# A change to a kernel

A Trainium2 kernel in raw Bass. Each change is traced through the code before it is run; then its result is given, and at the end why.

## The inputs

From the reference program:

~~~python
kernel_name = 'mk_gnn_preln_d4_gnn_r16_ca5f5a'
~~~

The reference program's inputs, by name, type and shape:

~~~text
x: float32 [6250, 128]
src: int32 [206250]
dst: int32 [206250]
edge_attr_10: float32 [206250, 10]
edge_weight: float32 [206250]
L0_gnn_weight: float32 [128, 128]
L0_gnn_bias: float32 [128]
L0_gnn_gamma: float32 [128]
L0_gnn_beta: float32 [128]
L1_gnn_Wq: float32 [128, 128]
L1_gnn_bq: float32 [128]
L1_gnn_Wk: float32 [128, 128]
L1_gnn_bk: float32 [128]
L1_gnn_Wv: float32 [128, 128]
L1_gnn_bv: float32 [128]
L1_gnn_We: float32 [128, 10]
L1_gnn_Wskip: float32 [128, 128]
L1_gnn_bskip: float32 [128]
L1_gnn_gamma: float32 [128]
L1_gnn_beta: float32 [128]
L2_gnn_W: float32 [128, 128]
L2_gnn_b: float32 [128]
L3_gnn_W: float32 [128, 128]
L3_gnn_W_self: float32 [128, 128]
~~~

## The kernel

This version passes the check below. Parts that the changes do not touch are left out, as marked.

~~~python
from contextlib import ExitStack
import concourse.bass as bass
from concourse import mybir
f32, bf16, i32, i16 = mybir.dt.float32, mybir.dt.bfloat16, mybir.dt.int32, mybir.dt.int16
ALU = mybir.AluOpType
ACT = mybir.ActivationFunctionType
AX = mybir.AxisListType
ENG = mybir.EngineType
P = 128
CH = 16
GR = 4
AR = 8
TABLES = 8
MASKED = 1.0e30
NOTHING = 1.0e29
LN_EPS = BN_EPS = 1e-5
def gnn_kernel(nc, x, src, dst, ea, ew, w0, b0, g0, be0, wq, bq, wk, bk, wv, bv, we, wskip, bskip,
               g1, be1, w2, b2, w3, wself, out):
    N, F = x.shape
    E = src.shape[0]
    ED = ea.shape[1]
    assert F == P
    W = (N + P - 1) // P
    NP = W * P
    T = (E + P - 1) // P
    assert T % GR == 0
    GN = T // GR + W - 1
    PB = (GN * GR + P - 1) // P
    PC = PB * P
    GQ = PC // GR
    NCH = PC // CH
    assert NCH % 2 == 0
    X1 = 1 + ED
    FX = F + X1
    XP = 3 * X1
    XX = 3 * XP
    SCALE = float(F) ** -0.5
    FAR = 1 << 13
    assert FAR >= NP + P
    FULL = N // P
    REST = N - FULL * P
    BLK = [(b, min(4, W - b)) for b in range(0, W, 4)]
    NB = len(BLK)
    QB = [(b, min(3, W - b)) for b in range(0, W, 3)]
    NQ = len(QB)
    assert N % 2 == 0
    FW = N // 2
    FP = T + FW - 1
    NBK = (FP + 63) // 64
    FB = NBK // 2
    assert FB * P == FP and FP == NBK * 64
    FA = (FW + P - 1) // P
    J = 2 * W
    HB = 16
    NPL = NBK // 4
    NPRE = NBK - NPL
    PRE_CH = NPRE * 4
    PRE_N = PRE_CH * 4
    PRE_T = NPRE * NB
    HALVES = (NB + 1) // 2
    AK = W + 2
    def dram(name, shape, dt):
        return nc.dram_tensor(name, shape, dt).ap()
    W1 = W + 1
    ROWS = P * W1
    def by_partition(t):
        return t.rearrange("(p w) f -> p w f", p=P)
# ... lines 68 to 81 left out
    bw_d = dram("weighted_blocks", [NPRE, P, W * P], f32)
    sums_d = dram("attention_sums", [(W + AR) * P, FX], f32)
    agg_d = [dram(f"node_sums{l}", [AK * P, F], f32) for l in range(2)]
    ctx = ExitStack()
    with ctx:
        def sb(name, shape, dt=f32):
            return ctx.enter_context(nc.sbuf_tensor(name, shape, dt))
        def sem(name):
            return ctx.enter_context(nc.semaphore(name))
        X = sb("X", [P, W, F])
        NH = max(W * F, CH * FX + CH * P + GR * P + AR * FX)
        NR1 = max((3 * W * FX + 1) // 2, 5 * CH * P, 4 * PC, FB * 2 * P, (3 * W * P + 1) // 2, 2 * TABLES * 4 * P)
        hflat = sb("H", [P, NH])[:, :]
        H = hflat[:, 0:W * F].rearrange("p (w f) -> p w f", f=F)
        HT = sb("HT", [P, max(NP, 2 * P * ED + PC, 2 * PC, 3 * CH * P)])[:, :]
        accflat = sb("ACC", [P, max(W * FX, 2 * PC + FW + 1, 4 * PC, 3 * FP // 2)])[:, :]
        ACC = accflat[:, 0:W * FX].rearrange("p (w f) -> p w f", f=FX)
        r1 = sb("R1", [P, NR1])[:, :]
        R2 = sb("R2", [P, 2 * CH * P], f32)
        G = sb("G", [P, CH, FX])
# ... lines 102 to 127 left out
        WT = sb("WT", [P, 3, P])
        C = sb("C", [P, FX])
        VX = sb("VX", [P, X1])
        VXT = sb("VXT", [X1, P])
        xbias = sb("xbias", [X1, 1])
        r2b = R2[:, :].bitcast(bf16)
        def pairs(ap):
            return ap.rearrange("p (b e) -> p b e", e=P)
# ... lines 136 to 140 left out
        at = 2 * P * ED
# ... lines 142 to 144 left out
        ea_parts = ea_flat.rearrange("p (a j e) -> p j a e", j=3, a=X1)
        assert at + XP * P // 2 <= NH
        rows_srcf = pairs(HT[:, 2 * P * ED:2 * P * ED + PC])
        prep = sb("prep", [P, 4 * PB + 3 * (W - 1)])
# ... lines 149 to 162 left out
        at = P + 5
# ... lines 164 to 174 left out
        at = 0
# ... lines 176 to 182 left out
        at = (at + FA * FB + 1) // 2
# ... lines 184 to 194 left out
        w_first = R2[:, at:at + NBK]
        assert at + NBK <= 2 * CH * P
        fine_rows = r1[:, 0:FB * 2 * P].rearrange("p (b k e) -> p b k e", k=2, e=P)
        fine_dst, fine_src = fine_rows[:, :, 0, :], fine_rows[:, :, 1, :]
# ... lines 199 to 207 left out
        hot_v = r2b[:, 2 * P * HB:2 * P * HB + 2 * J * HB].rearrange("p (u g j q) -> p u g j q", u=2, g=HB // 2, j=J)
        assert 2 * (P + J) * HB <= 4 * CH * P
        ramp = G[:, :, :].rearrange("p j f -> p (j f)").bitcast(bf16)[:, 0:2 * P].rearrange("p (j q) -> p j q", q=2)
        adj = htb[:, 0:2 * W * P].rearrange("p (u w c) -> p u w c", u=2, w=W)
# ... lines 212 to 216 left out
        QT = accflat[:, 0:NP]
        QK = QT.rearrange("p (w n) -> p w n", n=P)
        QX3 = r1b[0:X1, 0:3 * NP].rearrange("p (i m) -> p i m", i=3)
        q_rem = l2[0:X1, 0:2 * 4 * P].rearrange("p (u m) -> p u m", u=2)
        at = 0
        GT = r1[:, at:at + 2 * GR * P].rearrange("p (u j e) -> p u j e", u=2, j=GR)
        at += 2 * GR * P
        GX = r1[0:XX, at:at + AR * GR * P // 2].bitcast(bf16).rearrange("p (u m) -> p u m", u=AR)
        at += AR * GR * P // 2
        masked = r1[:, at:at + 3 * GR * P].rearrange("p (k m) -> p k m", k=3)
        BEHIND = at + 3 * GR * P
        assert BEHIND <= NR1
        penalty = r2b[:, 2 * CH * P:4 * CH * P].rearrange("p (u j e) -> p u j e", u=2, j=CH)
        G_att = [G[:, :, :], hflat[:, 0:CH * FX].rearrange("p (j f) -> p j f", f=FX)]
        at = CH * FX
        locrow = hflat[:, at:at + CH * P].bitcast(bf16).rearrange("p (u m) -> p u m", u=2)
        at += CH * P
        ET = hflat[:, at:at + GR * P].rearrange("p (j n) -> p j n", n=P)
        at += GR * P
        sums = hflat[:, at:at + AR * FX].rearrange("p (j f) -> p j f", f=FX)
        assert at + AR * FX <= NH
        queries = R2[:, 0:AR * P].rearrange("p (j n) -> p j n", n=P)
        extras = [l2[0:XX, j * P // 2:(j + 1) * P // 2].bitcast(bf16) for j in range(AR)]
        winrow = R2[:, 0:PC // 2].bitcast(i16)
        EXT = r1[0:X1, 0:NP]
        FG = (FB + 3) // 4
        ew_rows = l2[:, 0:2 * 4 * P].rearrange("p (u j e) -> p u j e", u=2, j=4)
        w_parts = cols_pc[:, PC:PC + 3 * 2 * P].bitcast(bf16).rearrange("p (k m) -> p k m", k=3)
        at = FP + (NBK * W + 1) // 2
        w_rem = accflat[:, at:at + 4 * P]
        assert at + 4 * P <= accflat.shape[1] and PC + 6 * P <= cols_pc.shape[1]
        BW_load = [o[:, 0:NP] for o in (accflat, r1)]
        BW_here = hflat[:, 0:NP]
        at = NP
        by_node = r1[:, at:at + 3 * 4 * P].rearrange("p (u m) -> p u m", u=3)
        assert at + 3 * 4 * P <= NR1 and FP // 2 + J * HB // 2 <= cols_pc.shape[1] and 5 * J * HB <= 4 * CH * P
        hot_s2 = G[:, :, :].rearrange("p j f -> p (j f)")[:, 0:P * HB].bitcast(bf16).rearrange("p (u g j q) -> p u g j q", u=2, g=HB // 2, j=P)
        ramp2 = G[:, :, :].rearrange("p j f -> p (j f)")[:, P * HB:P * HB + P].bitcast(bf16).rearrange("p (j q) -> p j q", q=2)
        pieces = [r2b[:, k * J * HB:(k + 1) * J * HB] for k in range(5)] + [cols_pc.bitcast(bf16)[:, FP:FP + J * HB]]
        hot_w = [[o.rearrange("p (g j q) -> p g j q", g=HB // 2, j=J) for o in pieces[3 * u:3 * u + 3]] for u in range(2)]
        hot_v2 = l2[:, 0:J * HB // 2].bitcast(bf16).rearrange("p (g j q) -> p g j q", g=HB // 2, j=J)
        h_node = l2[:, J * HB // 2:J * HB // 2 + 2 * P].rearrange("p (u f) -> p u f", u=2)
        blocks = [X[:, :, :].rearrange("p w f -> p (w f)"), HT[:, 0:NP]]
        columns2 = cols_pc[:, 0:320].bitcast(bf16).rearrange("p (u k q) -> p u k q", u=2, k=5)
        at = 0
        pieces_a = []
        for _ in range(7):
            pieces_a.append(accflat[:, at:at + J * HB // 2].bitcast(bf16).rearrange("p (g j q) -> p g j q", g=HB // 2, j=J))
            at += J * HB // 2
        hot_wa, hot_va = [pieces_a[0:3], pieces_a[3:6]], pieces_a[6]
        ramp_a = accflat[:, at:at + P].bitcast(bf16).rearrange("p (j q) -> p j q", q=2)
        at += P
        columns_a = accflat[:, at:at + 320].bitcast(bf16).rearrange("p (u k q) -> p u k q", u=2, k=5)
        at += 320
        staged = [accflat[:, at:at + 8 * P]]
        assert at + 8 * P <= accflat.shape[1]
        at = BEHIND
        hot_sa = r1[:, at:at + P * HB].bitcast(bf16).rearrange("p (u g j q) -> p u g j q", u=2, g=HB // 2, j=P)
        at += P * HB
        staged += [r1[:, at + k * 8 * P:at + (k + 1) * 8 * P] for k in range(3)]
        assert at + 3 * 8 * P <= NR1 and 4 * J * HB == NP == W * F
        H3T = r1[:, 0:NP]
        AGT = hflat[:, 0:NP]
        unordered = sb("unordered", [P, 1], i32)
        psum = ctx.enter_context(nc.psum_tensor("psum", [P, 8, 512], f32))
        def bank4(b):
            return psum[:, b, :].rearrange("p (k f) -> p k f", f=P)
        def dep(s):
            return psum[:, s // 3, (s % 3) * FX:(s % 3 + 1) * FX]
        s_w = sem("weights_loaded")
        s_wt = sem("weights_transposed")
        s_wtc = sem("transposed_weights_copied")
        s_x = sem("x_loaded")
        s_iota = sem("iota_written")
        s_const = sem("constants_written")
        s_padd = sem("dst_table_filled")
        s_pad = sem("src_and_weight_tables_filled")
        s_pade = sem("attribute_table_filled")
        s_linb = sem("linear_src_and_weights_loaded")
        s_lin = sem("linear_edges_loaded")
        s_cmp = sem("orders_edges_boundaries_counted")
        s_cmps = sem("orders_starts_boundaries_summed")
        s_place = sem("places_known")
        s_vp = sem("counting_step")
        s_vp2 = sem("placing_step")
        s_fd = sem("fine_prep_operands_written")
        s_hs = sem("fine_prep_products")
        s_frow = sem("fine_rows_gathered")
        s_fval = sem("fine_rows_are_numbers")
        s_ft = sem("fine_rows_transposed")
        s_ftv = sem("fine_values_copied")
        s_fts = sem("fine_sources_copied")
        s_hinit = sem("first_node_sums_stored")
        s_hsplit = sem("rows_split")
        s_hhi = sem("high_parts_written")
        s_o1 = sem("pair_one_hots_written")
        s_bm = sem("adjacency_built")
        s_ev = sem("adjacency_copied")
        s_ast = [sem("adjacency_stored0"), sem("adjacency_stored1")]
        s_al = [sem(f"weighted_block_then_adjacency_loaded{k}") for k in range(3)]
        s_ag = sem("block_aggregated")
        s_zr = sem("block_parts_added")
# ... lines 319 to 381 left out
        s_nmo = sem("old_maximum_ready")
        s_min = sem("new_maximum_ready")
        s_exp = sem("exponentials_ready")
        s_c = sem("correction_ready")
# ... lines 386 to 390 left out
        s_hv = sem("value_one_hots_written")
        s_wo = sem("weighted_one_hots_written")
# ... lines 393 to 403 left out
        TAIL = T * P - E
        assert 0 < TAIL and 0 < REST
        def fills(t, fill, m, end):
            for r0, r1_, c0 in [(T - 1, T, (P - TAIL) * m)] + [(r, min(r + P, end), 0) for r in range(T, end, P)]:
                for c in range(c0, P * m, P):
                    n = min(P, P * m - c)
                    yield t[r0:r1_, c:c + n], fill[0:r1_ - r0, 0:n]
# ... lines 411 to 413 left out
        WEIGHTS = 16 * (7 + 1 + 9 + 3)
        DST_PADS, PADS, ATTR_PADS = 16 * (1 + len(dst_fills)), 16 * (2 + len(src_ew_fills)), 16 * (1 + len(attr_fills))
        def load_windows(eng, first, n):
            return nc.values_load_multi_w_load_instructions(
                win[0:1, bass.ds(first, n)], engines=[eng], min_val=0, max_val=W - 1,
                skip_runtime_bounds_check_because="a count of at most W - 1 boundaries")[1]
        def load_flag(eng):
            return nc.values_load_multi_w_load_instructions(
                unordered[0:1, 0:1], engines=[eng], min_val=0, max_val=P,
                skip_runtime_bounds_check_because="a count of partitions")[1][0]
        assert PC % CH == 0 and GN >= 2 * AR
        def slot(p):
            return G_att[p // CH % 2][:, p % CH, :]
        def load_places(first, n):
            return nc.values_load_multi_w_load_instructions(
                put[0:1, bass.ds(first, n)], engines=[ENG.SP], min_val=0, max_val=W + AR - 1,
                skip_runtime_bounds_check_because="a window's number, or one of the places after them")[1]
        COLS_READY = 16 * (2 + FG)
        def block_of(i):
            return i // 3 * 4 + i % 3 if i < NPRE else 4 * (i - NPRE) + 3
        def step_of_turn(i, g):
            return 8 * i + 11 + 8 * g // NB
        def turns_in(k):
            i0 = max(0, (k - 18) // 8)
            return [(i, g) for i in range(i0, min(NPRE, i0 + 3)) for g in range(NB) if step_of_turn(i, g) == k]
        STEPS = max(GN + 5, step_of_turn(NPRE - 1, NB - 1) + 1)
# ... lines 440 to 445 left out
        number_of = {what: c for c, what in enumerate(made)}
        assert len(made) == len(number_of) == PRE_N + PRE_T
        def bank_beside(what):
            return (1, 2, 7)[number_of[what] % 3]
        def place_of(t):
            return NB * (4 * (t // NB) + 3) + t % NB
        def builds_after(n):
            m, place_ = n // (4 * NB), n % (4 * NB)
            if m >= NPL:
                return []
            return [PRE_N + 16 * m + u for u in range(16) if 3 * NB * u // 16 + 1 == place_]
        def one_hots_before(n):
            return [(PRE_CH + 4 * m + j, k) for m in range(NPL) for j in range(4) for k in range(5)
                    if 4 * NB * m + 3 * NB * 4 * j // 16 + 1 - 10 + 2 * k == n]
        @block.sync
        def _(sp):
# ... lines 462 to 530 left out
            def load_rows(c):
                if c >= 2:
                    sp.wait_ge(s_mem, c - 1)
                rows = loc_p[c * CH:(c + 1) * CH, :].rearrange("(a j) e -> a (j e)", a=1)
                sp.dma_start(locrow[:, c % 2, :], rows.broadcast_to([P, CH * P])).then_inc(s_lr[c % 2], 16)
            def load_attrs(m):
                if m >= 4:
                    sp.wait_ge(s_use, 2 * m - 6)
                h = m % 2 * CH // 2
                sp.dma_start(G_att[m // 2 % 2][:, h:h + CH // 2, F + 1:FX],
                             ea_p[m * CH // 2:(m + 1) * CH // 2, :].rearrange("j (e a) -> e j a", a=ED)).then_inc(s_ea[m % 4], 16)
            def load_queries(k):
                if k >= AR:
                    sp.wait_ge(s_row, k - AR + 1)
                number = numbers[k % GR]
                sp.dma_start(queries[:, k % AR, :], q_d[:, bass.ds(number, 1), :].rearrange("p a c -> p (a c)")).then_inc(s_qw[k % AR], 16)
                extra = x_d.rearrange("i a (w n) -> (i a) w n", n=P)[:, bass.ds(number, 1), :].broadcast_to([XP, 3, P])
                sp.dma_start(extras[k % AR], extra).then_inc(s_qw[k % AR], 16)
                parts = ea_x[k].rearrange("r j e -> r (j e)").unsqueeze(0).broadcast_to([3, XP, GR * P])
                sp.dma_start(GX[:, k % AR, :], parts).then_inc(s_qw[k % AR], 16)
            def put_sums(k):
                sp.wait_ge(s_acc, k + 1)
                sp.dma_start(sums_d.rearrange("(w n) f -> n w f", n=P)[:, bass.ds(places[k % GR], 1), :].rearrange("n a f -> n (a f)"),
                             sums[:, k % AR, :]).then_inc(s_fl[k % AR], 16)
# ... lines 555 to 567 left out
            def load_columns(i):
                o = columns_a if i < NPRE else columns2
                if i not in (0, 1, NPRE, NPRE + 1):
                    sp.wait_ge(s_wo, 4 * i - 4)
                b = block_of(i)
                sp.dma_start(o[:, i % 2], cols_d[:, :, 64 * b:64 * b + 64]).then_inc(s_pc[i % 2], 16)
            def store_turned(i, h):
                first, end = 8 * P * h, min(NP, 8 * P * (h + 1))
                c = HALVES * i + h
                sp.wait_ge(s_te, NB * i + min(NB, 2 * h + 2))
                sp.dma_start(bw_d[i][:, first:end], staged[c % 4][:, 0:end - first]).then_inc(s_bst[c % 4], 16)
# ... lines 579 to 581 left out
            AHEAD = 8
# ... lines 583 to 615 left out
            def load_block(i):
                if i >= 2:
                    sp.wait_ge(s_tm, NB * (block_of(i - 2) + 1))
                sp.dma_start(BW_load[i % 2], bw_d[i]).then_inc(s_al[i % 2], 16)
# ... lines 620 to 689 left out
            def gather_attrs(k):
                if k == 0:
                    pool.wait_ge(s_pade, ATTR_PADS)
                    pool.wait_ge(s_hsplit, 1)
                if k >= 2:
                    pool.wait_ge(s_eaw[k % 2], 16 * (k // 2))
                    pool.wait_ge(s_arl, 2 * k - 3)
                tile = bass.IndirectOffsetOnAxis(ap=toff[:, k:k + 1], axis=0)
                pool.indirect_dma_start(out=rows_ea[:, k % 2, :], out_offset=None, in_=ea_t, in_offset=tile).then_inc(s_eag[k % 2], 16)
            def gather_weights(r):
                g = r // 4
                if g >= 2:
                    pool.wait_ge(s_ft, 2 * FG + g - 1)
                tile = bass.IndirectOffsetOnAxis(ap=toff_f[:, r:r + 1], axis=0)
                pool.indirect_dma_start(out=ew_rows[:, g % 2, r % 4, :], out_offset=None, in_=ew_t, in_offset=tile).then_inc(s_hx[g % 2], 16)
            def add_nodes(l):
                for b in range(NBK):
                    first = pool.value_load(node0[0:1, b:b + 1], min_val=0, max_val=2 * FW - 2)
                    pool.wait_ge(s_me, l * NBK + b + 1)
                    if l * NBK + b > 0:
                        pool.wait_ge(s_pd, 16 * (l * NBK + b))
                    pool.dma_start(agg_d[l][bass.ds(first, P), :], node_s[:, b % 2, :], accum_op=ALU.add).then_inc(s_pd, 16)
                    if l == 0 and b % 4 == 3 and b // 4 < PB:
                        gather_attrs(b // 4)
                    if l == 0 and b < FB:
                        gather_weights(b)
# ... lines 716 to 734 left out
        def _(v):
            steps = [0]
            def step(ins):
                steps[0] += 1
                ins.then_inc(s_d, 1)
                v.wait_ge(s_d, steps[0])
            def tt(o, a, b, op):
                return v.tensor_tensor(o, a, b, op)
            def ts(o, a, s1, s2, op0, op1=ALU.bypass):
                return v.tensor_scalar(o, a, s1, s2, op0, op1)
            def reduce(o, a, op=ALU.add):
                return v.tensor_reduce(out=o, in_=a, op=op, axis=AX.X)
# ... lines 747 to 784 left out
            def placing(done, base, k, m):
                n = [0]
                def do(ins):
                    n[0] += 1
                    ins.then_inc(done, 1)
                    v.wait_ge(done, base + k * m + n[0])
                return do
            with v.If(load_flag(ENG.DVE) > 0):
                do = placing(s_vp, 0, 0, 0)
                do(ts(next_l, dst_l, 1, None, ALU.logical_shift_right))
                do(v.tensor_copy(hi, next_l))
                do(ts(hi, hi, float(FW), None, ALU.min))
# ... lines 797 to 840 left out
            ends = tile_dst.bitcast(i32)[:, :, P - 1]
            step(ts(ta_i.bitcast(i32), ends, P.bit_length(), None, ALU.logical_shift_right))
            step(ts(tb_i.bitcast(i32), ends, 1, None, ALU.logical_shift_right))
            step(ts(tb_i.bitcast(i32), tb_i.bitcast(i32), P - 1, None, ALU.bitwise_and))
            step(v.tensor_copy(ta, ta_i.bitcast(i32)))
# ... lines 846 to 861 left out
            step(ts(bb_i.bitcast(i32), ba_i.bitcast(i32), P - 1, None, ALU.bitwise_and))
            step(ts(ba_i.bitcast(i32), ba_i.bitcast(i32), P.bit_length() - 1, None, ALU.logical_shift_right))
            step(v.tensor_copy(ba, ba_i.bitcast(i32)))
            step(v.tensor_copy(bb, bb_i.bitcast(i32)))
            step(tt(bnd_c, ba.unsqueeze(2).broadcast_to([P, FA, FB]), iota[:, 0:FB].unsqueeze(1).broadcast_to([P, FA, FB]), ALU.is_equal))
            step(tt(bnd_r, bb.unsqueeze(2).broadcast_to([P, FA, P]), iota[:, :].unsqueeze(1).broadcast_to([P, FA, P]), ALU.is_equal))
            v.sem_inc(s_fd, 1)
            step(ts(halfc_i, iota_i[:, :], 1, None, ALU.logical_shift_right))
            step(v.tensor_copy(halfc, halfc_i))
            step(ts(part_i, iota_p[:, :], 1, None, ALU.bitwise_and))
# ... lines 872 to 902 left out
            PG = (PB + 3) // 4
            v.wait_ge(s_rows, 16 * PB)
            window, local = rows_src.bitcast(i32), rows_dst.bitcast(i32)
            step(ts(local, window, P - 1, None, ALU.bitwise_and))
            step(ts(window, window, P.bit_length() - 1, None, ALU.logical_shift_right))
            step(v.scalar_tensor_tensor(rows_srcf, local, float(W1), window, ALU.mult, ALU.add))
            v.sem_inc(s_srcf, 1)
# ... lines 910 to 914 left out
            v.wait_ge(s_ptd, PG)
            step(ts(fine_sw.bitcast(i32), fine_src.bitcast(i32), P.bit_length() - 1, None, ALU.logical_shift_right))
            step(ts(fine_src.bitcast(i32), fine_src.bitcast(i32), P - 1, None, ALU.bitwise_and))
            step(v.scalar_tensor_tensor(fine_dst, fine_dst.bitcast(i32), float(W), fine_sw.bitcast(i32), ALU.mult, ALU.add))
# ... lines 919 to 921 left out
            step(ts(nl_i.bitcast(i32), node, 1.0, None, ALU.mult))
            step(ts(nw_i.bitcast(i32), nl_i.bitcast(i32), P.bit_length() - 1, None, ALU.logical_shift_right))
            step(ts(nl_i.bitcast(i32), nl_i.bitcast(i32), P - 1, None, ALU.bitwise_and))
            step(v.tensor_copy(nl, nl_i.bitcast(i32)))
# ... lines 926 to 954 left out
            def pair_one_hots(q):
                u, at = q % 2, slice(q * HB, (q + 1) * HB)
                if q >= 2:
                    v.wait_ge(s_bm, 2 * q - 2)
                twos = "p (g q) -> p g q"
                tt(hot_s[:, u], sl_c[:, at].rearrange(twos, q=2).unsqueeze(2).broadcast_to([P, HB // 2, P, 2]),
                   ramp.unsqueeze(1).broadcast_to([P, HB // 2, P, 2]), ALU.is_equal)
                tt(hot_v[:, u], val_c[:, at].rearrange(twos, q=2).unsqueeze(2).broadcast_to([P, HB // 2, J, 2]),
                   ramp[:, 0:J, :].unsqueeze(1).broadcast_to([P, HB // 2, J, 2]), ALU.is_equal).then_inc(s_o1, 1)
            def add_parts(l, b):
                n = l * NBK + b
                v.wait_ge(s_ag, n + 1)
                if n >= 2:
                    v.wait_ge(s_mg, n - 1)
                ts(merge_s[:, b % 2, :], iota[:, :], mcol[:, b:b + 1], None, ALU.is_equal)
                reduce(sum_s[:, b % 2, :], psum[:, 4 + b % 2, 0:3 * F].rearrange("p (k f) -> p f k", k=3)).then_inc(s_zr, 1)
# ... lines 971 to 980 left out
            def attr_rest(k):
                v.wait_ge(s_ahm, 2 * k + 1)
                tt(ea_rem, rows_ea[:, k % 2, :].rearrange("p (e a) -> p a e", a=ED), ea_parts[:, 0, 1:X1, :], ALU.subtract).then_inc(s_arl, 1)
            def attr_low(k):
                v.wait_ge(s_ahm, 2 * k + 2)
                tt(ea_parts[:, 2, 1:X1, :], ea_rem, ea_parts[:, 1, 1:X1, :], ALU.subtract).then_inc(s_arl, 1)
            def weight_parts(g):
                n = min(4, FB - 4 * g) * P
                v.wait_ge(s_fts, FG + g + 1)
                tt(w_rem[:, 0:n], psum[:, 7, 0:n], w_parts[:, 0, 0:n], ALU.subtract).then_inc(s_ftv, 1)
                v.wait_ge(s_ftv, FG + 2 * g + 1)
                step(v.tensor_copy(w_parts[:, 1, 0:n], w_rem[:, 0:n]))
                tt(w_parts[:, 2, 0:n], w_rem[:, 0:n], w_parts[:, 1, 0:n], ALU.subtract).then_inc(s_ftv, 1)
# ... lines 994 to 1011 left out
            def batch_norm(l, use, gamma, beta):
# ... lines 1013 to 1027 left out
                for b, (w0_, n) in enumerate(BLK):
                    v.wait_ge(s_bt, l * NB + b + 1)
                    full = n if w0_ + n < W else n - 1
                    if full:
                        o = X[:, w0_:w0_ + full, :]
# ... lines 1033 to 1053 left out
            step(v.tensor_copy(win[:, :], of_group[0:1, :]))
            step(ts(l2[0:1, 0:P].bitcast(i32), iota_i[0:1, :], AR - 1, None, ALU.bitwise_and))
            step(ts(l2[0:1, P:2 * P], l2[0:1, 0:P].bitcast(i32), float(W), None, ALU.add))
            for first in range(0, GQ, P):
                n = min(P, GQ - first)
                step(tt(turn_of[:, first:first + n], l2[0:1, P:P + n], of_group[0:1, first:first + n], ALU.subtract))
            step(tt(turn_of[:, 0:GQ - 1], turn_of[:, 0:GQ - 1], same_w[0:1, 1:GQ], ALU.mult))
            step(v.memset(turn_of[:, GN - 1:GQ], 0.0))
            step(tt(put[:, :], turn_of, of_group[0:1, :], ALU.add))
            for b, (w0_, n) in enumerate(BLK):
                at = slice(w0_ * P, (w0_ + n) * P)
                rest = q_rem[:, b % 2, 0:n * P]
                v.wait_ge(s_qh, 2 * b + 1)
                v.scalar_tensor_tensor(rest, psum[0:X1, 6 + b % 2, 0:n * P], xbias[:, 0:1], QX3[:, 0, at],
                                       ALU.add, ALU.subtract).then_inc(s_qx, 1)
                v.wait_ge(s_qx, 2 * b + 1)
                step(v.tensor_copy(QX3[:, 1, at], rest))
                tt(QX3[:, 2, at], rest, QX3[:, 1, at], ALU.subtract).then_inc(s_qx, 1)
            v.wait_ge(s_tab, 32)
            v.wait_ge(s_trc, 2 * NB)
            step(v.memset(sums, 0.0))
            for u in range(2):
                step(v.memset(G_att[u][:, :, F:F + 1], 1.0))
            v.sem_inc(s_att, 1)
            oldm, newm, dif, corr = (att[:, k, :] for k in range(4))
            def mask_rows(c):
                v.wait_ge(s_lr[c % 2], 16 * (c // 2 + 1))
                ts(penalty[:, c % 2], pairs(locrow[:, c % 2, :]), row[:, 0:1], MASKED, ALU.not_equal, ALU.mult).then_inc(s_mem, 1)
            def hot_step(q, k):
                i = q // 4
                beside = q < PRE_CH
                u, at = q % 2, slice(q % 4 * HB, (q % 4 + 1) * HB)
                columns = (columns_a if beside else columns2)[:, i % 2, :, at]
                hs = (hot_sa if beside else hot_s2)[:, u]
                hv = hot_va if beside else hot_v2
                hw = (hot_wa if beside else hot_w)[u]
                rp = ramp_a if beside else ramp2
                twos = "p (g q) -> p g q"
                if k == 0:
                    if q % 4 == 0:
                        v.wait_ge(s_pc[i % 2], 16 * (i // 2 + 1))
                    if q >= 2:
                        v.wait_ge(s_wb, 4 * q - 4)
                    tt(hs, columns[:, 1].rearrange(twos, q=2).unsqueeze(2).broadcast_to([P, HB // 2, P, 2]),
                       rp.unsqueeze(1).broadcast_to([P, HB // 2, P, 2]), ALU.is_equal)
                elif k == 1:
                    if q >= 1:
                        v.wait_ge(s_wo, q)
                    tt(hv, columns[:, 0].rearrange(twos, q=2).unsqueeze(2).broadcast_to([P, HB // 2, J, 2]),
                       rp[:, 0:J, :].unsqueeze(1).broadcast_to([P, HB // 2, J, 2]), ALU.is_equal).then_inc(s_hv, 1)
                else:
                    if k == 2:
                        v.wait_ge(s_hv, q + 1)
                    ins = tt(hw[k - 2], hv, columns[:, k].rearrange(twos, q=2).unsqueeze(2).broadcast_to([P, HB // 2, J, 2]), ALU.mult)
                    if k == 4:
                        ins.then_inc(s_wo, 1)
            v.wait_ge(s_qd, 32 * NB)
            step(v.tensor_copy(ramp_a, iota[:, :].unsqueeze(2).broadcast_to([P, P, 2])))
            mask_rows(0)
            for k in range(GN + 5):
                p, q = k - 1, k - 4
                if p in range(GN):
                    if p:
                        v.wait_ge(s_min, p)
                    tt(oldm[:, p % CH:p % CH + 1], newm[:, (p - 1) % CH:(p - 1) % CH + 1], anew[:, p:p + 1], ALU.max).then_inc(s_nmo, 1)
                if q in range(GN):
                    v.wait_ge(s_use, q + 1)
                    v.wait_ge(s_c, q + 1)
                    if q:
                        v.wait_ge(s_acc, q)
                    if q >= AR:
                        v.wait_ge(s_fl[q % AR], 16 * (q // AR))
                    v.scalar_tensor_tensor(sums[:, q % AR, :], sums[:, (q - 1) % AR, :], corr[:, q % CH:q % CH + 1],
                                           psum[:, 6, 0:FX], ALU.mult, ALU.add).then_inc(s_acc, 1)
                if p in range(GN):
                    v.wait_ge(s_row, p + 1)
                    if p >= 3:
                        v.wait_ge(s_et, p - 2)
                    if p * GR % CH == 0:
                        v.wait_ge(s_mem, p * GR // CH + 1)
                    v.wait_ge(s_nmo, p + 1)
                    at = p * GR % CH
                    v.tensor_tensor_reduce(out=masked[:, p % 3, :], in0=psum[:, 3 + p % 2, :],
                                           in1=penalty[:, p * GR // CH % 2, at:at + GR, :].rearrange("p j e -> p (j e)"),
                                           scale=1.0, scalar=oldm[:, p % CH:p % CH + 1],
                                           op0=ALU.add, op1=ALU.min, accum_out=newm[:, p % CH:p % CH + 1]).then_inc(s_min, 1)
                    if k % 4 == 2 and (k // 4 + 1) * CH < GN * GR:
                        mask_rows(k // 4 + 1)
                    v.wait_ge(s_min, p + 1)
                    ts(dif[:, p % CH:p % CH + 1], newm[:, p % CH:p % CH + 1], oldm[:, p % CH:p % CH + 1], stay[:, p:p + 1],
                       ALU.subtract, ALU.min).then_inc(s_dif, 1)
                if k < 2 * PRE_CH:
                    for j in range(2) if k % 2 == 0 else range(2, 5):
                        hot_step(k // 2, j)
            v.wait_ge(s_acc, GN)
            den = lns[:, 0, :]
            for b, (w0_, n) in enumerate(BLK):
                c = next(c for c in range(4) if b < NB * (c + 1) // 4)
                if b == NB * c // 4:
                    at = slice(w0_, min(W, 4 * (NB * (c + 1) // 4)))
                    v.wait_ge(s_ea[c], 16 * len(range(c, (GN + 1) // 2, 4)) + 16)
                    step(ts(den[:, at], ACC[:, at, F], 1.0e-37, None, ALU.max))
                    step(v.reciprocal(den[:, at], den[:, at]))
                o = ACC[:, w0_:w0_ + n, :]
                tt(o, o, den[:, w0_:w0_ + n].unsqueeze(2).broadcast_to([P, n, FX]), ALU.mult).then_inc(s_agn, 1)
            v.wait_ge(s_agn, NB)
            batch_norm(1, 1, cols[:, 5:6], cols[:, 6:7])
            layer_norm(2)
            v.sem_inc(s_h, 1)
            step(v.tensor_copy(ramp2, iota[:, :].unsqueeze(2).broadcast_to([P, P, 2])))
            def add_sources(n):
                w0_, k = BLK[n % NB]
                o = HT[:, w0_ * P:(w0_ + k) * P]
                v.wait_ge(s_tm, n + 1)
                if n < NB:
                    v.tensor_copy(o, psum[:, 5 + n % 3, 0:k * P]).then_inc(s_ta, 1)
                else:
                    v.wait_ge(s_ta, n - NB + 1)
                    tt(o, o, psum[:, 5 + n % 3, 0:k * P], ALU.add).then_inc(s_ta, 1)
# ... lines 1173 to 1177 left out
            def add_blocks(use):
                for b, (w0_, n) in enumerate(BLK):
                    v.wait_ge(s_mo, use * NB + b + 1)
                    o = X[:, w0_:w0_ + n, :]
                    tt(o, o, bank4(2 + b % 2)[:, 0:n, :], ALU.add).then_inc(s_moc, 1)
                v.wait_ge(s_moc, (use + 1) * NB)
# ... lines 1184 to 1197 left out
        def _(t):
            def mm(o, lhs_t, rhs, start=True, stop=True):
                return nc.tensor.matmul(o, lhs_t, rhs, start=start, stop=stop)
            t.wait_ge(s_w, WEIGHTS)
            t.wait_ge(s_const, 1)
            for k, m in enumerate((2, 3, 4)):
                nc.tensor.transpose(bank4(6)[:, k, :], Wm[:, m, :], ident[:, :])
            mm(psum[:, 4, 0:FX], Wm[:, 1, :], C[:, :])
            mm(psum[:, 4, FX:FX + 1], C[:, 0:F], cols[:, 3:4])
            mm(psum[0:X1, 4, FX + 1:FX + 2], C[:, F:FX], cols[:, 3:4])
            nc.tensor.transpose(psum[0:X1, 5, 0:P], VX[:, :], ident[:, :]).then_inc(s_wt, 1)
            t.wait_ge(s_cmp, 1)
# ... lines 1210 to 1238 left out
            PG = (PB + 3) // 4
            t.wait_ge(s_loc, 1)
            def to_columns(a, rows):
                for g in range(PG):
                    n = min(4, PB - 4 * g)
                    for j in range(n):
                        last_ins = nc.tensor.transpose(bank4(g)[:, j, :], rows[:, 4 * g + j, :], ident[:, :])
                    last_ins.then_inc(s_pt, 1)
            assert PG <= 4
            t.wait_ge(s_srcf, 1)
            to_columns(0, rows_srcf)
# ... lines 1250 to 1268 left out
            def build(b, u):
                n = 8 * b + u
                if u % 2 == 0:
                    t.wait_ge(s_o1, n // 2 + 1)
                if n >= 2:
                    t.wait_ge(s_ev, n - 1)
                for k in range(8):
                    q = 8 * (u % 2) + k
                    last_ins = mm(psum[:, 2 * (u % 2) + k // 4, k % 4 * P:k % 4 * P + J],
                                  hot_s[:, n // 2 % 2, q // 2, :, q % 2], hot_v[:, n // 2 % 2, q // 2, :, q % 2])
                last_ins.then_inc(s_bm, 1)
            def aggregate(l, b, block, windows):
                for w in windows:
                    last_ins = mm(psum[:, 4 + b % 2, 0:3 * F], block[:, w, :], H3[:, w, :, :].rearrange("p k f -> p (k f)"),
                                  start=w == 0, stop=w == W - 1)
                if w == W - 1:
                    last_ins.then_inc(s_ag, 1)
            def merge(l, b):
                n = l * NBK + b
                t.wait_ge(s_zr, n + 1)
                if l == 0 and n >= 1:
                    t.wait_ge(s_me, n)
                if l == 1:
                    t.wait_ge(s_me, n - 1)
                mm(psum[:, 6 + b % 2 * l, 0:F], merge_s[:, b % 2, :], sum_s[:, b % 2, :]).then_inc(s_mg, 1)
            def transposes(use, view, given=None, rows=P):
                t.wait_ge(s_trc, use * NB)
                for b, (w0_, n) in enumerate(BLK):
                    if given is not None:
                        t.wait_ge(given, b + 1)
                    if b >= 2:
                        t.wait_ge(s_trc, use * NB + b - 1)
                    for j in range(n):
                        last_ins = nc.tensor.transpose(bank4(b % 2)[0:rows, j, :], view(w0_ + j), ident[:, :])
                    last_ins.then_inc(s_tr, 1)
            def products(use, emit):
                t.wait_ge(s_moc, use * NB)
                for b, (w0_, n) in enumerate(BLK):
                    if b >= 2:
                        t.wait_ge(s_moc, use * NB + b - 1)
                    emit(2 + b % 2, w0_, n).then_inc(s_mo, 1)
            def transposes_back(l):
                t.wait_ge(s_bn, l + 1)
                for b, (w0_, n) in enumerate(BLK):
                    if b >= 2:
                        t.wait_ge(s_btc, l * NB + b - 1)
                    for j in range(n):
                        w = w0_ + j
                        m = min(P, N - w * P)
                        last_ins = nc.tensor.transpose(bank4(4 + b % 2)[0:m, j, :], HT[:, w * P:w * P + m], ident[:, :])
                    last_ins.then_inc(s_bt, 1)
            def turn_weights(g):
                n = min(4, FB - 4 * g)
                t.wait_ge(s_hx[g % 2], 16 * sum(min(4, FB - 4 * h) for h in range(g % 2, g + 1, 2)))
                if g >= 1:
                    t.wait_ge(s_ftv, FG + 2 * g - 1)
                for j in range(n):
                    last_ins = nc.tensor.transpose(bank4(7)[:, j, :], ew_rows[:, g % 2, j, :], ident[:, :])
                last_ins.then_inc(s_ft, 1)
# ... lines 1328 to 1351 left out
            for b, (w0_, n) in enumerate(BLK):
# ... lines 1353 to 1355 left out
                mm(psum[:, 4 + b % 2, 0:n * P], C[:, 0:F], HT[:, w0_ * P:(w0_ + n) * P])
                mm(psum[0:X1, 6 + b % 2, 0:n * P], C[:, F:FX], HT[:, w0_ * P:(w0_ + n) * P]).then_inc(s_q, 1)
            t.wait_ge(s_qx, 2 * NB)
            t.wait_ge(s_qh, 2 * NB)
            t.wait_ge(s_att, 1)
            def wait_for_bank(c):
                if c >= 3:
                    kind, before = made[c - 3]
                    t.wait_ge(s_we if kind == "build" else s_te, before + 1)
            def build_weighted(n):
                beside = n < PRE_N
                q, i = n // 4, n % 4
                hs, hw = (hot_sa, hot_wa) if beside else (hot_s2, hot_w)
                bank = bank_beside(("build", n)) if beside else n % 3
                if i == 0:
                    t.wait_ge(s_wo, q + 1)
                if beside:
                    wait_for_bank(number_of["build", n])
                else:
                    t.wait_ge(s_we, max(PRE_N, n - 2))
                for k in range(4):
                    r = 4 * i + k
                    for part in range(3):
                        last_ins = mm(psum[:, bank, k * P:k * P + J], hs[:, q % 2, r // 2, :, r % 2],
                                      hw[q % 2][part][:, r // 2, :, r % 2], start=part == 0, stop=part == 2)
                last_ins.then_inc(s_wb, 1)
            def turn_beside(i, g):
                w0_, n = BLK[g]
                if g == 0:
                    t.wait_ge(s_we, 16 * i + 16)
                wait_for_bank(number_of["turn", NB * i + g])
                o = blocks[i % 2].rearrange("p (c w) -> p c w", w=W)
                bank = bank_beside(("turn", NB * i + g))
                for j in range(n):
                    last_ins = nc.tensor.transpose(bank4(bank)[:, j, :], o[:, :, w0_ + j], ident[:, :])
                last_ins.then_inc(s_tt, 1)
            for k in range(STEPS):
                turns = turns_in(k)
                if k - 4 in range(GN):
                    t.wait_ge(s_etc, k - 3)
                    if k % 2 == 0:
                        t.wait_ge(s_ea[(k - 4) // 2 % 4], 16 * ((k - 4) // 8 + 1))
                    if k >= 5:
                        t.wait_ge(s_acc, k - 4)
                    for j in range(GR):
                        last_ins = mm(psum[:, 6, 0:FX], ET[:, j, :], slot(GR * (k - 4) + j), start=j == 0, stop=j == GR - 1)
                    last_ins.then_inc(s_use, 1)
                if k - 3 in range(GN):
                    t.wait_ge(s_exp, k - 2)
                    if k >= 4:
                        t.wait_ge(s_etc, k - 3)
                    for j in range(GR):
                        last_ins = nc.tensor.transpose(bank4(5)[:, j, :], masked[:, (k - 3) % 3, j * P:(j + 1) * P], ident[:, :])
                    last_ins.then_inc(s_et, 1)
                if 2 * k - 5 in range(PRE_N):
                    build_weighted(2 * k - 5)
                if k - 1 in range(GN):
                    t.wait_ge(s_gt, k)
                    if k >= 3:
                        t.wait_ge(s_min, k - 2)
                    t.wait_ge(s_qw[(k - 1) % AR], 48 * ((k - 1) // AR + 1))
                    o = psum[:, 3 + (k - 1) % 2, :]
                    mm(o, extras[(k - 1) % AR], GX[:, (k - 1) % AR, :], stop=False)
                    last_ins = mm(o, queries[:, (k - 1) % AR, :], GT[:, (k - 1) % 2, :, :].rearrange("p j e -> p (j e)"), start=False)
                    last_ins.then_inc(s_row, 1)
                if k in range(GN):
                    t.wait_ge(s_g[k % 8], 64 * (k // 8 + 1))
                    if k >= 1:
                        t.wait_ge(s_gt, k)
                    for j in range(GR):
                        last_ins = nc.tensor.transpose(bank4(0)[:, j, :], slot(GR * k + j)[:, 0:F], ident[:, :])
                    last_ins.then_inc(s_t, 1)
                for i, g in turns[0:1]:
                    turn_beside(i, g)
                if 2 * k - 4 in range(PRE_N):
                    build_weighted(2 * k - 4)
                for i, g in turns[1:2]:
                    turn_beside(i, g)
            transposes(2, lambda w: ACC[:, w, 0:F], s_agn)
            transposes(3, lambda w: ACC[:, w, F:FX], rows=X1)
            t.wait_ge(s_trc, 4 * NB)
            def attention_out(bank, w, n):
                nodes = slice(w * P, (w + n) * P)
                o = psum[:, bank, 0:n * P]
                mm(o, WT[:, 0, :], AGT[:, nodes], stop=False)
                mm(o, VXT[:, :], EXT[:, nodes], start=False, stop=False)
                return mm(o, WT[:, 1, :], HT[:, nodes], start=False)
            t.wait_ge(s_x, 96)
            products(1, attention_out)
            transposes_back(1)
            t.wait_ge(s_h, 3)
            t.wait_ge(s_btc, 2 * NB)
            def turn(n):
                w0_, k = BLK[n % NB]
                m = n // NB // 4
                c = NB * m + n % NB
                if n % NB == 0:
                    t.wait_ge(s_we, PRE_N + 16 * m + 16)
                t.wait_ge(s_te, PRE_T + max(0, c - 1))
                o = BW_here.rearrange("p (c w) -> p c w", w=W)
                for j in range(k):
                    last_ins = nc.tensor.transpose(bank4(3 + c % 2)[:, j, :], o[:, :, w0_ + j], ident[:, :])
                last_ins.then_inc(s_tt, 1)
            def send(n):
# ... lines 1460 to 1463 left out
                if b % 4 == 3:
                    c = NB * (b // 4) + n % NB
                    t.wait_ge(s_te, PRE_T + c + 1)
                    weights = by_node[:, c % 3, 0:k * P]
                else:
                    i = b // 4 * 3 + b % 4
                    if n % NB == 0:
# ... lines 1471 to 1482 left out
            def scattered_out(bank, w, n):
                for j in range(n):
                    o = bank4(bank)[:, j, :]
                    mm(o, HT[:, (w + j) * P:(w + j + 1) * P], WT[:, 2, :], stop=False)
                    ins = mm(o, ones[0:1, :], b2row[:, :], start=False)
                return ins
# ... lines 1489 to 1504 left out
            def plain_out(bank, w, n):
                for j in range(n):
                    o = bank4(bank)[:, j, :]
                    mm(o, HT[:, (w + j) * P:(w + j + 1) * P], Wm[:, 5, :], stop=False)
                    ins = mm(o, H3T[:, (w + j) * P:(w + j + 1) * P], Wm[:, 6, :], start=False)
                return ins
            products(3, plain_out)
        @block.scalar
        def _(act):
            def activation(o, a, f, **kw):
                return nc.scalar.activation(o, a, f, **kw)
# ... lines 1516 to 1518 left out
            for o, m in ((C[:, F:F + 1], bk), (VX[:, 0:1], bv), (cols[:, 0:1], b0), (cols[:, 1:2], g0),
                         (cols[:, 2:3], be0), (cols[:, 3:4], bq), (cols[:, 4:5], bskip), (cols[:, 5:6], g1),
                         (cols[:, 6:7], be1)):
                act.dma_start(o, m.rearrange("(p a) -> p a", a=1)).then_inc(s_w, 16)
            act.dma_start(C[:, F + 1:FX], we).then_inc(s_w, 16)
            act.dma_start(VX[:, 1:X1], we).then_inc(s_w, 16)
            act.dma_start(b2row[:, :], b2.rearrange("(a n) -> a n", a=1)).then_inc(s_w, 16)
            act.wait_ge(s_w, WEIGHTS)
            act.wait_ge(s_wt, 1)
            activation(C[:, :], psum[:, 4, 0:FX], ACT.Copy, scale=-SCALE)
            activation(cols[:, 7:8], psum[:, 4, FX:FX + 1], ACT.Copy, scale=-SCALE)
            activation(xbias[:, :], psum[0:X1, 4, FX + 1:FX + 2], ACT.Copy, scale=-SCALE)
            activation(VXT[:, :], psum[0:X1, 5, 0:P], ACT.Copy)
            activation(WT[:, :, :], bank4(6)[:, 0:3, :], ACT.Copy).then_inc(s_wtc, 1)
            def layer_norm(l):
                act.wait_ge(s_lnc, l + 1)
                activation(HT[:, 0:NP], hflat[:, 0:NP], ACT.Square).then_inc(s_lnq, 1)
                act.wait_ge(s_lnv, l + 1)
                activation(lns[:, 2, :], lns[:, 1, :], ACT.Sqrt).then_inc(s_lns, 1)
# ... lines 1538 to 1544 left out
            def copy_nodes(l, b):
                n = l * NBK + b
                act.wait_ge(s_mg, n + 1)
                if n >= 2:
                    act.wait_ge(s_pd, 16 * (n - 1))
                activation(node_s[:, b % 2, :], psum[:, 6 + b % 2 * l, 0:F], ACT.Copy).then_inc(s_me, 1)
            def attr_high(k):
                act.wait_ge(s_eag[k % 2], 16 * (k // 2 + 1))
                if k >= 1:
                    act.wait_ge(s_axw, 16 * GR * k)
                activation(ea_parts[:, 0, 1:X1, :], rows_ea[:, k % 2, :].rearrange("p (e a) -> p a e", a=ED), ACT.Copy).then_inc(s_ahm, 1)
            def attr_middle(k):
                act.wait_ge(s_arl, 2 * k + 1)
                activation(ea_parts[:, 1, 1:X1, :], ea_rem, ACT.Copy).then_inc(s_ahm, 1)
            def weights_high(g):
                n = min(4, FB - 4 * g) * P
                act.wait_ge(s_ft, 2 * FG + g + 1)
                if g >= 1:
                    act.wait_ge(s_vs, 16 * (2 + g))
                activation(w_parts[:, 0, 0:n], psum[:, 7, 0:n], ACT.Copy).then_inc(s_fts, 1)
# ... lines 1565 to 1584 left out
            def copy_blocks(use, o, rows=P):
                for b, (w0_, n) in enumerate(BLK):
                    act.wait_ge(s_tr, use * NB + b + 1)
                    activation(o[:, w0_ * P:(w0_ + n) * P], psum[0:rows, b % 2, 0:n * P], ACT.Copy).then_inc(s_trc, 1)
            def sum_products(use, o, func, bias):
                for b, (w0_, n) in enumerate(BLK):
                    end = min((w0_ + n) * P, N)
                    act.wait_ge(s_mo, use * NB + b + 1)
                    activation(o[:, w0_ * P:end], psum[:, 2 + b % 2, 0:end - w0_ * P], func, bias=bias,
                               accum_out=bsum[:, b:b + 1]).then_inc(s_moc, 1)
            def batch_norm(l, func, scratch):
                act.wait_ge(s_bnc, l + 1)
                activation(scratch[:, 0:N], HT[:, 0:N], ACT.Square, bias=bns[:, 1:2], accum_out=bns[:, 2:3]).then_inc(s_bnq, 1)
                act.wait_ge(s_bnv, l + 1)
                activation(bns[:, 3:4], bns[:, 3:4], ACT.Sqrt).then_inc(s_bns, 1)
                act.wait_ge(s_bna, l + 1)
                activation(HT[:, 0:N], HT[:, 0:N], func, bias=bns[:, 5:6], scale=bns[:, 4:5]).then_inc(s_bn, 1)
# ... lines 1602 to 1618 left out
            def copy_weighted(n):
                act.wait_ge(s_wb, n + 1)
                units = bank4(bank_beside(("build", n)) if n < PRE_N else n % 3)[:, :, 0:J]
                if n < PRE_N:
                    m, i = n // 16, n % 16
# ... lines 1624 to 1627 left out
                    o = blocks[m % 2][:, i * 4 * J:(i + 1) * 4 * J]
                else:
                    m, i = (n - PRE_N) // 16, (n - PRE_N) % 16
                    if i == 0 and m >= 1:
# ... lines 1632 to 1634 left out
            def copy_turned_beside(i, g):
                n = BLK[g][1] * P
                c = HALVES * i + g // 2
                act.wait_ge(s_tt, NB * i + g + 1)
                if g % 2 == 0 and c >= 4:
                    act.wait_ge(s_bst[c % 4], 16 * (c // 4))
                at = g % 2 * 4 * P
                activation(staged[c % 4][:, at:at + n], psum[:, bank_beside(("turn", NB * i + g)), 0:n], ACT.Copy).then_inc(s_te, 1)
            for k in range(STEPS):
# ... lines 1644 to 1649 left out
                if k - 2 in range(GN):
                    p = k - 2
                    act.wait_ge(s_min, p + 1)
                    e = masked[:, p % 3, :]
                    activation(e, e, ACT.Exp, bias=newm[:, p % CH:p % CH + 1], scale=-1.0).then_inc(s_exp, 1)
                    act.wait_ge(s_dif, p + 1)
# ... lines 1656 to 1680 left out
            def copy_turned(n):
                k = BLK[n % NB][1]
                c = NB * (n // NB // 4) + n % NB
                act.wait_ge(s_tt, PRE_T + c + 1)
                if c >= 3:
                    act.wait_ge(s_tm, place_of(c - 3) + 1)
                activation(by_node[:, c % 3, 0:k * P], psum[:, 3 + c % 2, 0:k * P], ACT.Copy).then_inc(s_te, 1)
# ... lines 1688 to 1699 left out
_INS = ["x", "src", "dst", "edge_attr_10", "edge_weight", "L0_gnn_weight", "L0_gnn_bias", "L0_gnn_gamma",
# ... lines 1701 to 1703 left out
def kernel(**inputs):
# ... lines 1705 to 1710 left out
    for name in _INS:
        a = _np.ascontiguousarray(inputs[name])
        arrays[f"in_{name}_dram"] = a
        args.append(nc.dram_tensor(f"in_{name}_dram", a.shape, _mybir.dt.from_np(a.dtype), kind="ExternalInput").ap())
    shape = inputs["x"].shape
    args.append(nc.dram_tensor("out_0_dram", shape, _mybir.dt.float32, kind="ExternalOutput").ap())
# ... lines 1717 to 1720 left out
~~~

## The check

Each version is built for the chip and then run in the instruction-level simulator with its race detector on. The run must end, and the outputs must be finite and agree with the reference within bounds. A version can fail by a data race, a semaphore race, a deadlock, NaN or inf, wrong values, a read of memory that it has not written, or a refusal by the build. The simulator fills memory that was never written with NaN and refuses most reads of bytes that still belong to an earlier tile.

## Change 1, to the kernel above

~~~diff
--- before.py
+++ after.py
@@ -283,6 +283,9 @@
             return psum[:, b, :].rearrange("p (k f) -> p k f", f=P)
         def dep(s):
             return psum[:, s // 3, (s % 3) * FX:(s % 3 + 1) * FX]
+        words_p = psum[:, 4, 0:320].rearrange("p (u k) -> p u k", u=2)
+        columns_p = psum[:, 4, 0:320].bitcast(bf16).rearrange("p (u k q) -> p u k q", u=2, k=5)
+        words_a = columns_a.rearrange("p u k q -> p u (k q)").bitcast(i32)
         s_w = sem("weights_loaded")
         s_wt = sem("weights_transposed")
         s_wtc = sem("transposed_weights_copied")
@@ -1083,7 +1086,7 @@
                 i = q // 4
                 beside = q < PRE_CH
                 u, at = q % 2, slice(q % 4 * HB, (q % 4 + 1) * HB)
-                columns = (columns_a if beside else columns2)[:, i % 2, :, at]
+                columns = (columns_p if beside else columns2)[:, i % 2, :, at]
                 hs = (hot_sa if beside else hot_s2)[:, u]
                 hv = hot_va if beside else hot_v2
                 hw = (hot_wa if beside else hot_w)[u]
@@ -1092,6 +1095,8 @@
                 if k == 0:
                     if q % 4 == 0:
                         v.wait_ge(s_pc[i % 2], 16 * (i // 2 + 1))
+                        if beside:
+                            step(ts(words_p[:, i % 2].bitcast(i32), words_a[:, i % 2], 0, None, ALU.logical_shift_right))
                     if q >= 2:
                         v.wait_ge(s_wb, 4 * q - 4)
                     tt(hs, columns[:, 1].rearrange(twos, q=2).unsqueeze(2).broadcast_to([P, HB // 2, P, 2]),
@@ -1133,7 +1138,7 @@
                         v.wait_ge(s_mem, p * GR // CH + 1)
                     v.wait_ge(s_nmo, p + 1)
                     at = p * GR % CH
-                    v.tensor_tensor_reduce(out=masked[:, p % 3, :], in0=psum[:, 3 + p % 2, :],
+                    v.tensor_tensor_reduce(out=masked[:, p % 3, :], in0=psum[:, 3, :],
                                            in1=penalty[:, p * GR // CH % 2, at:at + GR, :].rearrange("p j e -> p (j e)"),
                                            scale=1.0, scalar=oldm[:, p % CH:p % CH + 1],
                                            op0=ALU.add, op1=ALU.min, accum_out=newm[:, p % CH:p % CH + 1]).then_inc(s_min, 1)
@@ -1411,10 +1416,10 @@
                     build_weighted(2 * k - 5)
                 if k - 1 in range(GN):
                     t.wait_ge(s_gt, k)
-                    if k >= 3:
-                        t.wait_ge(s_min, k - 2)
+                    if k >= 2:
+                        t.wait_ge(s_min, k - 1)
                     t.wait_ge(s_qw[(k - 1) % AR], 48 * ((k - 1) // AR + 1))
-                    o = psum[:, 3 + (k - 1) % 2, :]
+                    o = psum[:, 3, :]
                     mm(o, extras[(k - 1) % AR], GX[:, (k - 1) % AR, :], stop=False)
                     last_ins = mm(o, queries[:, (k - 1) % AR, :], GT[:, (k - 1) % 2, :, :].rearrange("p j e -> p (j e)"), start=False)
                     last_ins.then_inc(s_row, 1)
~~~

### Trace

1. The diff, hunk by hunk.
 - Hunk 1 adds `words_p` (PSUM bank 4, 320 words as [P, 2, 160]), `columns_p` (the same bytes as bf16 [P, 2, 5, 64]) and `words_a` (`columns_a` as i32).
 - Hunk 2 makes `hot_step` read `columns_p` instead of `columns_a` when `beside`.
 - Hunk 3 adds a VectorE shift by 0, at `q % 4 == 0`, from `words_a[:, i % 2]` to `words_p[:, i % 2]`, wrapped in `step` (semaphore `s_d`).
 - Hunk 4 makes the masked minimum read bank 3 always, where it read bank 3 + p % 2.
 - Hunk 5 makes the TensorE row product write bank 3 always and wait `s_min >= k - 1` from k = 2, where it waited k - 2 from k = 3.

2. Shapes. `columns_a` takes 320 fp32 words, so 640 bf16 = 2 × 5 × 64. Flattened over k and q, each half is 320 bf16 = 160 i32. `words_p` halves are 160 words. `psum[:, 4, 0:320]` is 1280 bytes of the 2048-byte bank. `columns_p` half u starts at byte 640u, as does `words_p` half u. Names: `columns_a` and `psum` are both defined above the insertion point. The views agree byte for byte.

3. Is the new instruction legal? VectorE reads SBUF and writes PSUM as i32. The Trainium skill's PSUM page allows 4-byte VectorE writes there and warns that narrower ones replace the whole word. Here the write is 4 bytes wide, so two bf16 travel in one word. An arithmetic `ts` on i32 would pass through fp32 and lose bits above 2^24. The op is `logical_shift_right` by 0, and the skill's page on VectorE operands says logical shifts are exact on raw bits. Negative weight parts set the sign bit of a word and survive a shift by 0. The copy is exact.

4. Are the new reads legal? `tt(hs, columns[:, 1]..., rp...)` has one PSUM tensor and `ramp_a` in SBUF. The `hv` compare is likewise. `tt(hw[k - 2], hv, columns[:, k]...)` has `hv` in SBUF. Each takes one PSUM tensor input, so the two-PSUM-inputs limit of that PSUM page is not met. bf16 reads need 2-byte alignment only, and the outputs are bf16 in SBUF. The operand views have the old shapes and strides.

5. Who writes `columns_p` before the first read? At q = 0, k = 0: `v.wait_ge(s_pc[0], 16)` for the DMA of `load_columns(0)`, then the copy, then `step` waits on `s_d` for its own increment, then `hs` is built. q = 1, 2, 3 read the same half. q = 4 has i = 1, waits `s_pc[1] >= 16` and copies half 1. q = 8, i = 2 waits `s_pc[0] >= 32` and rewrites half 0. The last block, i = NPRE - 1, behaves alike. The copy covers all five columns of the half, so none is read unwritten.

6. Could the rewrite at q = 8 overtake readers of half 0? The last reader is q = 3, whose k = 4 product increments `s_wo` to 4. Step k = 1 of q = 7 waits `s_wo >= 7`, earlier on the same queue. So these readers have completed.

7. Could the DMA overwrite `columns_a` half 0 before the copy read it? `load_columns(2)` waits `s_wo >= 4`. That follows q = 3, and the i = 0 copy was finished by its `step` before q = 0. The source may be overwritten then.

8. `s_d` bookkeeping. `step` counts `steps[0]` in Python and waits for exactly that count; the loop is unrolled and no run-time conditional surrounds `hot_step`. The extra increments merely shift later counts, which are computed the same way. No printed line of another engine waits on `s_d`.

9. Bank 4 against other engines. Inside the attention loop TensorE writes banks 0 (`slot` transposes), 5 (`masked` transposes), 6 (products), 1, 2, 7 (`bank_beside`) and now 3. ScalarE reads those it evacuates; its printed reads include banks 1, 2 and 7. None names bank 4 in the loop.

10. Bank 4 before the loop: the query products write `psum[:, 4 + b % 2, ...]`. Their copies go to `QT`, stored to DRAM. VectorE waits `s_qd >= 32 * NB` before writing `ramp_a`. With J·HB = 32W, the seven pieces occupy 112W words and `ramp_a` begins at 112W, inside `QT`'s 128W words, so that wait must cover the `QT` stores and hence the earlier reads of bank 4. The copying lines are left out, but the overlap gives that wait its meaning. The first `words_p` write follows it.

11. Bank 4 after the loop: `transposes_back(1)` waits `s_bn >= 2`, which follows the attention loop and VectorE's batch norm, and `turn` comes later still. `columns_p` is read only for `q < PRE_CH`, in the loop.

12. Bank 3 with one buffer. k = 1: row 0, no wait, first use in the loop. k = 2: row 1 waits `s_min >= 1`, so minimum 0 has read the bank. k = 10: row 9 waits `s_min >= 9`, so minimum 8 is done. Last, k = GN: row GN - 1 waits GN - 1. `s_min` is attached to the reading instruction, so it marks completion. The minimum of p waits `s_row >= p + 1`. The product opens with the default `start=True` and adds with `start=False`; no other group shares bank 3. Write and read alternate.

13. Does the tighter wait close a cycle? Row k - 1, TensorE trip k, now needs minimum k - 2, VectorE trip k - 1. Take k = 10: minimum 8 needs `s_row >= 9` (trip 9), `s_et >= 6` (trip 8), and before it on the queue sum 5 with `s_use >= 6` (trip 9) and `s_c >= 6`, which rests on differences published by VectorE trip 6. Earlier `hot_step` calls: at trip 8, q = 4 waits `s_wb >= 12`, so build 11, which is 2·8 - 5, TensorE trip 8. All are earlier than row 9 on TensorE.

14. For general k, trip k - 1's sum needs use k - 5, from TensorE trip k - 1, and an odd trip's hot steps wait only on VectorE's own counters. At k = 2, minimum 0 needs row 0 and mask 0 only.

15. Could the sync queue close it? The column block i is needed at VectorE trip 8i and its buffer frees at `s_wo >= 4i - 4`, about trip 8i - 9. `load_queries(k)` waits on a row 8 back, with `put_sums` of 8 places. The new wait tightens by one trip against a slack of about eight, but the issue order on that queue is left out, so this closes only in part.

16. At the end, trips k > GN emit no rows, and minimum GN - 1 still meets `s_row` = GN. The exponent stage reads `masked`, whose three slots and `s_et` wait are unchanged. Only overlap is lost.

17. Weighing. No data race, illegal operand or changed value follows from the printed lines. The riskiest new access is the `words_p` write in bank 4, formerly TensorE's row buffer; it is closed by `o = psum[:, 3, :]` with `t.wait_ge(s_min, k - 1)`, and before the loop by `v.wait_ge(s_qd, 32 * NB)`. Residual risk lies in the unseen sync order and the widening bitcast. The forecast is a pass.

Verdict before the run: it passes the check (chance of passing: 84 in 100).

### Result

The version passed the check. It also gave the right result on a Trainium2 chip.

## Why change 1 passed

A near version failed with a data race:

~~~text
PsumBankConflict: PSUM bank conflict (core 0): PE WRITE(psum) and the earlier DVE READ(psum) both use PSUM bank 6, partitions 0-31, and nothing orders them: the earlier instruction is DVE instruction #1039 and engine PE is only synchronized with DVE instructions through #1032.
Prior Instruction I-22755 : DVE TensorTensor wait:S[weighted_one_hots_written]>=1 out=[dt.bfloat16@ACC_set+9408:[[15360, 128], [1, 1568]]] in=[dt.bfloat16@psum_set+6440:[[8192, 128], [2, 8], [0, 98], [1, 2]], dt.bfloat16@ACC_set+10976:[[15360, 128], [0, 8], [1, 196]]] op=AluOpType.is_equal  update:S[value_one_hots_written]++1
[cut]
~~~

From that version to this one:

~~~diff
--- before.py
+++ after.py
@@ -284,8 +284,7 @@
         def dep(s):
             return psum[:, s // 3, (s % 3) * FX:(s % 3 + 1) * FX]
-        words_p = psum[:, 6, FX + 1:FX + 1 + 320].rearrange("p (u k) -> p u k", u=2)
-        columns_p = psum[:, 6, FX + 1:FX + 1 + 320].bitcast(bf16).rearrange("p (u k q) -> p u k q", u=2, k=5)
+        words_p = psum[:, 4, 0:320].rearrange("p (u k) -> p u k", u=2)
+        columns_p = psum[:, 4, 0:320].bitcast(bf16).rearrange("p (u k q) -> p u k q", u=2, k=5)
         words_a = columns_a.rearrange("p u k q -> p u (k q)").bitcast(i32)
-        assert FX + 1 + 320 <= 512
         s_w = sem("weights_loaded")
         s_wt = sem("weights_transposed")
@@ -1140,5 +1139,5 @@
                     v.wait_ge(s_nmo, p + 1)
                     at = p * GR % CH
-                    v.tensor_tensor_reduce(out=masked[:, p % 3, :], in0=psum[:, 3 + p % 2, :],
+                    v.tensor_tensor_reduce(out=masked[:, p % 3, :], in0=psum[:, 3, :],
                                            in1=penalty[:, p * GR // CH % 2, at:at + GR, :].rearrange("p j e -> p (j e)"),
                                            scale=1.0, scalar=oldm[:, p % CH:p % CH + 1],
@@ -1418,8 +1417,8 @@
                 if k - 1 in range(GN):
                     t.wait_ge(s_gt, k)
-                    if k >= 3:
-                        t.wait_ge(s_min, k - 2)
+                    if k >= 2:
+                        t.wait_ge(s_min, k - 1)
                     t.wait_ge(s_qw[(k - 1) % AR], 48 * ((k - 1) // AR + 1))
-                    o = psum[:, 3 + (k - 1) % 2, :]
+                    o = psum[:, 3, :]
                     mm(o, extras[(k - 1) % AR], GX[:, (k - 1) % AR, :], stop=False)
                     last_ins = mm(o, queries[:, (k - 1) % AR, :], GT[:, (k - 1) % 2, :, :].rearrange("p j e -> p (j e)"), start=False)
~~~

The easiest place to break was the bank of the copied columns. VectorE reads `columns_p` in many `hot_step` calls while TensorE runs ahead, and the Trainium skill's PSUM page says two engines collide in one bank × quadrant even at disjoint columns.

The near version put the columns in bank 6, after `psum[:, 6, 0:FX]`. Its message pairs a PE write with DVE #1039, while PE is synchronized only through #1032. That instruction waits for `weighted_one_hots_written` >= 1, so it is the `hv` compare of q = 1. The PE instruction is cut, but in the printed loop only the sum product writes bank 6. The compare belongs to VectorE trip 2, and `t.wait_ge(s_acc, k - 4)`, met from k = 5 on, would cover it, so the writer is the product of k = 4, which does not meet that wait. At later trips that wait covers only the column reads queued before the sum it counts, not those after it.

Here the columns lie in `psum[:, 4, 0:320]`, and `o = psum[:, 3, :]` takes TensorE out of bank 4 during the loop. That leaves the row product one buffer, which holds because `t.wait_ge(s_min, k - 1)` lets row k - 1 start only after minimum k - 2 has read bank 3. Keeping the old wait k - 2 with one bank would leave that read unordered (not run). The copy itself stays exact: a logical shift by 0 moves raw 4-byte words.

The trace in hindsight. The forecast was right. Steps 9 and 12 decided it: no printed loop access by another engine names bank 4, and row and minimum alternate in bank 3. One word is too strong: step 14 says minimum 0 needs row 0 and mask 0 "only", yet it also waits `s_nmo` and stands on VectorE's queue behind the `s_pc[0]` wait of the first `hot_step`; `load_columns(0)` itself takes no wait, so no cycle shows there. Recounted: `ramp_a` starts at 112W words, which is 10976 bf16 at W = 49, as the message prints; build 11 falls in TensorE trip 8; column buffer i frees in VectorE trip 8i - 9. Step 10 rested on left-out copies into `QT`, step 11 on the left-out batch norm, and step 15 on the left-out sync order; step 9 saw only ScalarE's printed reads. The pass settles those doubts for this version in the simulator, and the chip run gave the right result.

To carry over. When VectorE operands move into PSUM, check that no other engine uses that whole bank while they are read, not merely those columns. When a double buffer is cut to one bank to make room, check that the writer's wait moves one trip closer and closes no cycle.
